# A change to a kernel

A Trainium2 kernel in raw Bass. Each change is traced through the code before it is run; then its result is given, and at the end why.

## The inputs

From the reference program:

~~~python
kernel_name = 'mk_conv_preact_d1_conv_nchw512_e91004'
_drawn_inputs = setup_inputs
def setup_inputs(seed: int = 0):
    np.random.seed(seed)
    _w = jnp.asarray
    def _rec_inputs():
        import jax
        import jax.numpy as jnp
        _gk = jax.random.key(seed)
        x = -7.109e-05 + 0.9999 * jax.random.normal(jax.random.fold_in(_gk, 1), (2, 512, 256, 256), jnp.float32)
        return x
    x = _rec_inputs()
    def _L0_conv_setup():
        import jax, jax.numpy as jnp
        import numpy as np
        B, C, H, W = (2, 512, 256, 256)
        EPS = 1e-05
        def _dwconv(x, k):
            return jax.lax.conv_general_dilated(x, k, window_strides=(1, 1), padding='VALID', dimension_numbers=('NCHW', 'OIHW', 'NCHW'), feature_group_count=x.shape[1])
        def _bn_relu(y, gamma, beta):
            m = jnp.mean(y, axis=(0, 2, 3), keepdims=True)
            v = jnp.var(y, axis=(0, 2, 3), keepdims=True)
            yn = (y - m) * jax.lax.rsqrt(v + EPS)
            return jax.nn.relu(yn * gamma.reshape(1, -1, 1, 1) + beta.reshape(1, -1, 1, 1))
        key = jax.random.key(seed)
        ks = jax.random.split(key, 11)
        inp = {'x': jax.random.normal(ks[0], (B, C, H, W), dtype=jnp.float32), 'w1': jax.random.normal(ks[1], (C, 1, H, 1), dtype=jnp.float32) * 0.05, 'w2': jax.random.normal(ks[2], (C, 1, 1, W), dtype=jnp.float32) * 0.05, 'g1': jax.random.uniform(ks[3], (C,), dtype=jnp.float32) + 0.5, 'b1': jax.random.normal(ks[4], (C,), dtype=jnp.float32) * 0.1, 'g2': jax.random.uniform(ks[5], (C,), dtype=jnp.float32) + 0.5, 'b2': jax.random.normal(ks[6], (C,), dtype=jnp.float32) * 0.1, 'lw1': jax.random.normal(ks[7], (2 * C, C), dtype=jnp.float32) * 0.02, 'lb1': jax.random.normal(ks[8], (2 * C,), dtype=jnp.float32) * 0.02, 'lw2': jax.random.normal(ks[9], (C, 2 * C), dtype=jnp.float32) * 0.02, 'lb2': jax.random.normal(ks[10], (C,), dtype=jnp.float32) * 0.02}
        return inp
    _L0_conv_all = _L0_conv_setup()
    _L0_conv_in = {k: v for k, v in _L0_conv_all.items() if k in ('w1', 'w2', 'g1', 'b1', 'g2', 'b2', 'lw1', 'lb1', 'lw2', 'lb2', )}
    del _L0_conv_all
    return {
        "x": x,
        "L0_conv_w1": _L0_conv_in["w1"],
        "L0_conv_w2": _L0_conv_in["w2"],
        "L0_conv_g1": _L0_conv_in["g1"],
        "L0_conv_b1": _L0_conv_in["b1"],
        "L0_conv_g2": _L0_conv_in["g2"],
        "L0_conv_b2": _L0_conv_in["b2"],
        "L0_conv_lw1": _L0_conv_in["lw1"],
        "L0_conv_lb1": _L0_conv_in["lb1"],
        "L0_conv_lw2": _L0_conv_in["lw2"],
        "L0_conv_lb2": _L0_conv_in["lb2"],
    }
def setup_inputs(seed=0):
    import zlib
    import numpy as np
    out = dict(_drawn_inputs(seed))
    spreads = {}
    factors = {'L0_conv_w1': 3.719,
     'L0_conv_w2': 181.262,
     'L0_conv_g1': 8.0,
     'L0_conv_b1': 17.115,
     'L0_conv_b2': 8.0,
     'L0_conv_lb1': 200.0,
     'L0_conv_lb2': 200.0,
     'L0_conv_g2': 8.0}
    for name, (base, spread) in spreads.items():
        noise = np.random.default_rng([zlib.crc32(name.encode()), seed]).standard_normal(out[name].shape)
        drawn = base * np.exp(spread * noise) if base else spread * noise
        out[name] = jnp.asarray(drawn.astype(out[name].dtype))
    for name, factor in factors.items():
        out[name] = (out[name] * factor).astype(out[name].dtype)
    return out
~~~

## The kernel

This version passes the check below. Parts that the changes do not touch are left out, as marked.

~~~python
import concourse.bass as bass
from concourse import mybir
from contextlib import ExitStack
P = 128
B, C, H, W = 2, 512, 256, 256
G = 32
CG = C // G
E = P // CG
JR = H // E
JH = JR // 2
UNITS = 2 * G
S = 9
HALF = JH * W
QG = 4
Q = G // QG
GB = P // CG
HID = 2 * C
HT = HID // P
CT = C // P
GROUP_N = CG * H * W
BN_N = B * W
EPS = 1e-5
POOL_ROWS = 3
DVE_ROWS = JH - POOL_ROWS
SET = 4
SETS = 4
LEFT = 32
FIRST = UNITS // 2
FG = G // 2
FQ = Q // 2
RING3 = 19
KEPT = 4
HELD = 5
REWORK = FIRST - KEPT
AHEAD = 3
LAST_ORDER = list(range(UNITS - HELD, UNITS)) + list(range(UNITS - HELD))
def slot_of(u, b):
    if u < RING3:
        return u % 3 + 4 * b
    if u < FIRST:
        return u % 4 + 4 * b
    if b == 0:
        return u % 4
    return 8 if u == UNITS - HELD else 4 + u % 2 + 2 * (u >= UNITS - 2)
def rework_slot(r):
    return (8, 6, 7)[r % AHEAD]
def last_slot(i):
    return (8 + i) % S if i < 1 or i % S == 0 else (3 + i % S) % 8
LOADS = [[] for _ in range(S)]
STORES = [[] for _ in range(S)]
for _u in range(FIRST):
    for _b in range(B):
        LOADS[slot_of(_u, _b)].append(("x", _u, _b))
for _u in range(FIRST, UNITS):
    for _b in range(B):
        LOADS[slot_of(_u, _b)].append(("x", _u, _b))
for _r in range(REWORK):
    LOADS[rework_slot(_r)].insert(len(LOADS[rework_slot(_r)]) - 1, ("re", _r))
    STORES[rework_slot(_r)].append(("re", _r))
for _u in range(FIRST - KEPT, UNITS):
    STORES[slot_of(_u, 0)].append(("x", _u, 0))
for _i in range(UNITS):
    if _i >= HELD:
        LOADS[last_slot(_i)].append(("last", _i))
    STORES[last_slot(_i)].append(("last", _i))
def landed(slot, key):
    return 16 * (LOADS[slot].index(key) + 1)
def written(slot, key):
    return 16 * (STORES[slot].index(key) + 1)
def conv_preact(nc, x, w1, w2, g1, b1, g2, b2, w2_rows, lw1, lb1, lw2, lb2, out):
    f32 = mybir.dt.float32
    bf16 = mybir.dt.bfloat16
    ALU = mybir.AluOpType
    ACT = mybir.ActivationFunctionType
    AX = mybir.AxisListType
    x_v = x.rearrange("b (g c) (e j) w -> g (c e) b (j w)", c=CG, e=E)
    out_v = out.rearrange("b (g c) (e j) w -> g (c e) b (j w)", c=CG, e=E)
    with ExitStack() as ctx:
        def sb(name, shape, dt=f32):
            return ctx.enter_context(nc.sbuf_tensor(name, shape, dt))
        def pb(name):
            return ctx.enter_context(nc.psum_tensor(name, [P, 512], f32))
        def sem(name):
            return ctx.enter_context(nc.semaphore(name))
# ... lines 85 to 88 left out
        w1_sb = sb("w1_sb", [P, G, JR])
        w2_c = sb("w2_c", [P, CT, W])
        w2_copy = sb("w2_copy", [P, 2, W])
        spread = sb("spread", [P, GB, P])
        prod = sb("prod", [P, B, POOL_ROWS, W])
        tree = sb("tree", [P, 2, B, POOL_ROWS, LEFT])
        mul_junk = sb("mul_junk", [P, 2, SET, W], mybir.dt.float8e5)
        sq_junk = sb("sq_junk", [P, HALF], mybir.dt.float8e5)
        mixed = sb("mixed", [P, CT, C])
        z = sb("z", [P, 2, B * W])
        w2_sb = z[:].rearrange("p i n -> p (i n)").rearrange("p (g j) -> p g j", g=G)
        prob = z[0:1, 0, :]
        own = sb("own", [P, CG])
        own2 = sb("own2", [P, 2, 2 * CG])
        fold4 = sb("fold4", [P, 32])
        sel = sb("sel", [P, 2, E, 2 * CG])
        ident = sb("ident", [P, P])
        sum_rows = sb("sum_rows", [P, 2, QG, CG])
        row_mask = sb("row_mask", [P, 2])
        share = sb("share", [P, 1])
        one = sb("one", [1, 1])
        minus_half = sb("minus_half", [P, QG * B + B])
        eps = sb("eps", [P, 2])
        y2s = sb("y2s", [P, 2 * QG, B, JR])
        affine_in = sb("affine_in", [P, 4, G])
        affine = sb("affine", [P, 2, 2, Q])
        lb1_sb = sb("lb1_sb", [P, HT])
        bias = sb("bias", [1, C])
        tap_part = sb("tap_part", [P, 2, G])
        tap_sum = sb("tap_sum", [P, 2, 2, Q // 2])
        y_part = sb("y_part", [P, 2, B * W])
        y_sum = sb("y_sum", [P, G, B])
        sq_sum = sb("sq_sum", [P, 2, G, B])
        nmean, var = sb("nmean", [P, QG * B + B]), sb("var", [P, QG * B + B])
        rstd_a = sb("rstd_a", [P, FQ, QG * B + B])
        nmr_a = sb("nmr_a", [P, FQ, QG * B + B])
        rstd_b = sb("rstd_b", [P, FG, 2 * B])
        nmr_b = sb("nmr_b", [P, FG, 2 * B])
        off = sb("off", [P, 2, B])
        bn_st = sb("bn_st", [P, 2, 6])
        bn_mv = sb("bn_mv", [P, 2, 2])
        bn_var = sb("bn_var", [P, 2])
        bn_rstd = sb("bn_rstd", [P, 2])
        bn_a = sb("bn_a", [P, 2])
        bn_m = sb("bn_m", [P, 2])
        bn_b = sb("bn_b", [P, 2])
        dots = sb("dots", [P, Q, B])
        neg_max = sb("neg_max", [1, 1])
        exp_sum = sb("exp_sum", [1, 1])
        prob_c = sb("prob_c", [P, CT])
        prob_g = sb("prob_g", [P, G])
        scale = sb("scale", [P, B, G])
        shift = sb("shift", [P, B, G])
        ps_w2 = [pb("ps_w2_0"), pb("ps_w2_1")]
        ps_part = [pb("ps_part0"), pb("ps_part1")]
        ps_y1 = pb("ps_y1")
        ps_y2 = pb("ps_y2")
        ps_m = pb("ps_m")
        ps_l = pb("ps_l")
        x_loaded = [sem(f"x_loaded{s}") for s in range(S)]
        x_stored = [sem(f"x_stored{s}") for s in range(S)]
        w1_loaded, w2_loaded, w2c_loaded, small_loaded = (
# ... lines 151 to 174 left out
        var_ready, rstd_ready = sem("var_ready"), sem("rstd_ready")
# ... lines 176 to 178 left out
        exp_asked, exp_done = sem("exp_asked"), sem("exp_done")
        prob_ready, prob_turned, prob_copied, prob_spread, prob_taken = (
            sem(n) for n in ("prob_ready", "prob_turned", "prob_copied", "prob_spread", "prob_taken"))
# ... lines 182 to 184 left out
        block = ctx.enter_context(nc.Block())
        def bc(ap, n):
            return ap.unsqueeze(len(ap.shape)).to_broadcast(list(ap.shape) + [n])
        def stage(q, n):
            return 16 * q + n
        def batch_of(g):
            return g // QG if g < FG else FQ + g - FG
        def quad_of_batch(k):
            if k < FQ:
                return k
            g = FG + k - FQ
            if g == G - 1:
                return Q - 1
            return g // QG - 1 if g % QG == 0 and g > FG else None
        def part_of(u):
            return slice((u % 2) * HALF, (u % 2 + 1) * HALF)
        @block.sync
        def _(sp):
            def free_of_statistics(u, b):
                sp.wait_ge(rows_done, SETS * (2 * u + b + 1))
                sp.wait_ge(squared, 2 * u + b + 1)
                if u < FIRST:
                    sp.wait_ge(multiplied, 2 * u + b + 1)
                sp.wait_ge(pe_read_x, u + 1)
            def load(u, b):
                s = slot_of(u, b)
                n = LOADS[s].index(("x", u, b))
                if n == 0 and s in (3, 7):
                    sp.wait_ge(mixed_copied, CT)
                    sp.wait_ge(bias_copied, 1)
                elif n:
                    before = LOADS[s][n - 1]
                    if before in STORES[s]:
                        sp.wait_ge(x_stored[s], written(s, before))
                    else:
                        free_of_statistics(before[1], before[2])
                sp.dma_start(xs[:, s, :], x_v[u // 2, :, b, part_of(u)]).then_inc(x_loaded[s], 16)
            def load_again(r):
                s = rework_slot(r)
                if r >= AHEAD:
                    sp.wait_ge(x_stored[s], written(s, ("re", r - AHEAD)))
                elif r:
                    free_of_statistics(FIRST - 3 + r, 1)
                sp.dma_start(xs[:, s, :], x_v[r // 2, :, 0, part_of(r)]).then_inc(x_loaded[s], 16)
# ... lines 229 to 235 left out
            for i, v in enumerate((g1, b1, g2, b2)):
                sp.dma_start(affine_in[:, i], v.unsqueeze(0).to_broadcast([GB, CG, G])).then_inc(small_loaded, 16)
            sp.dma_start(lb1_sb[:], lb1).then_inc(small_loaded, 16)
            sp.dma_start(bias[:], lb2).then_inc(small_loaded, 16)
# ... lines 240 to 243 left out
            sp.dma_start(lw2_sb, lw2.rearrange("(o p) c -> p o c", p=P)).then_inc(lw2_loaded, 16)
            for u in range(3, FIRST):
                for b in range(B):
                    load(u, b)
            load_again(0)
            load(FIRST, 1)
            load(FIRST + 1, 1)
            load_again(1)
            load_again(2)
            for i in range(0, KEPT, 2):
                u = FIRST - KEPT + i
                sp.wait_ge(scaled_first, i // 2 + 1)
                sp.dma_start(out_v[u // 2, :, 0, part_of(u)], xs[:, slot_of(u, 0), :]
                             ).then_inc(x_stored[slot_of(u, 0)], 16)
            for u in range(FIRST, UNITS):
                load(u, 0)
                if u >= FIRST + 2:
                    load(u, 1)
                if u - FIRST + AHEAD < REWORK:
                    load_again(u - FIRST + AHEAD)
            for i in range(HELD, UNITS):
                s, u = last_slot(i), LAST_ORDER[i]
                if i < S:
                    sp.wait_ge(x_stored[s], written(s, ("x", UNITS - S + i, 0)))
                else:
                    sp.wait_ge(x_stored[s], written(s, ("last", i - S)))
                sp.dma_start(xs[:, s, :], x_v[u // 2, :, 1, part_of(u)]).then_inc(x_loaded[s], 16)
            for s in range(S):
                sp.wait_ge(x_stored[s], 16 * len(STORES[s]))
        @block.gpsimd
        def _(pool):
            n = [0]
            def then_wait(ins):
                n[0] += 1
                ins.then_inc(pool_step, 1)
                pool.wait_ge(pool_step, n[0])
            def select(t, pattern, base, mult, op, fill):
                return nc.gpsimd.affine_select(out=t, in_=t, compare_op=op, fill=fill, base=base,
                                               pattern=pattern, channel_multiplier=mult)
            then_wait(nc.gpsimd.memset(spread[:], 0.0))
            then_wait(select(spread[:].rearrange("p g (c e) -> p g c e", e=E),
                             [[-CG, GB], [-1, CG], [0, E]], 0, 1, ALU.not_equal, 1.0))
            pool.sem_inc(masks_built, 1)
            then_wait(nc.gpsimd.memset(own[:], 1.0))
            then_wait(select(own[:], [[-E, CG]], 0, 1, ALU.is_ge, 0.0))
            then_wait(select(own[:], [[E, CG]], E - 1, -1, ALU.is_ge, 0.0))
            def build(g):
                qp = g // QG % 2
                if g % QG < 2:
                    nc.gpsimd.tensor_copy(taps[:, g % 2, :, CG * (1 - qp):CG * (2 - qp)],
                                          own[:].unsqueeze(1).to_broadcast([P, JR, CG]))
                nc.gpsimd.tensor_tensor(
                    taps[:, g % 2, :, CG * qp:CG * (qp + 1)], own[:].unsqueeze(1).to_broadcast([P, JR, CG]),
                    bc(w1_sb[:, g, :], CG), ALU.mult).then_inc(taps_ready, 1)
            pool.wait_ge(w1_loaded, 16)
            build(0)
            build(1)
            then_wait(nc.gpsimd.memset(own2[:], 0.0))
            then_wait(nc.gpsimd.tensor_copy(own2[:, 0, 0:CG], own[:]))
            then_wait(nc.gpsimd.tensor_copy(own2[:, 1, CG:2 * CG], own[:]))
            then_wait(nc.gpsimd.memset(ident[:], 0.0))
            then_wait(select(ident[:], [[-1, P]], 0, 1, ALU.not_equal, 1.0))
            then_wait(nc.gpsimd.memset(sum_rows[:], 0.0))
            then_wait(select(sum_rows[:], [[CG, 2], [-32, QG], [-1, CG]], -CG, 1, ALU.not_equal, 1.0 / GROUP_N))
            then_wait(nc.gpsimd.memset(share[:], 1.0 / GROUP_N))
            then_wait(nc.gpsimd.memset(one[:], 1.0))
            then_wait(nc.gpsimd.memset(fold4[:], 0.0))
            for a in range(4):
                then_wait(select(fold4[:], [[-1, 32]], -32 * a, 1, ALU.not_equal, 1.0))
            pool.sem_inc(masks_built, 1)
            def tree_unit(u):
                g = u // 2
                for b in range(B):
                    s = slot_of(u, b)
                    pool.wait_ge(x_loaded[s], landed(s, ("x", u, b)))
                    if b == 0:
                        pool.wait_ge(w2_copied, g + 1)
                        if u:
                            pool.wait_ge(tree_done, 2 * u)
                    nc.gpsimd.tensor_tensor(
                        prod[:, b], xs[:, s, DVE_ROWS * W:].rearrange("p (r w) -> p r w", w=W),
                        w2_copy[:, g % 2].unsqueeze(1).to_broadcast([P, POOL_ROWS, W]), ALU.mult
                    ).then_inc(multiplied, 1)
                for b in range(B):
                    pool.wait_ge(multiplied, 2 * u + b + 1)
                    nc.gpsimd.tensor_tensor(prod[:, b, :, 0:128], prod[:, b, :, 0:128], prod[:, b, :, 128:256],
                                            ALU.add).then_inc(added, 1)
                for b in range(B):
                    pool.wait_ge(added, 4 * u + b + 1)
                    nc.gpsimd.tensor_tensor(prod[:, b, :, 0:64], prod[:, b, :, 0:64], prod[:, b, :, 64:128],
                                            ALU.add).then_inc(added, 1)
                if u >= 2:
                    pool.wait_ge(y2_done, u - 1)
                for b in range(B):
                    pool.wait_ge(added, 4 * u + 2 + b + 1)
                    nc.gpsimd.tensor_tensor(tree[:, u % 2, b], prod[:, b, :, 0:32], prod[:, b, :, 32:64],
                                            ALU.add).then_inc(tree_done, 1)
            def group_factors(k):
                q = quad_of_batch(k)
                if k < FQ:
                    r, m, width = rstd_a[:, k], nmr_a[:, k], QG * B + B
                else:
                    r, m, width = rstd_b[:, k - FQ], nmr_b[:, k - FQ], (B if q is None else 2 * B)
                pool.wait_ge(var_ready, k + 1)
                then_wait(nc.gpsimd.tensor_tensor(r[:, 0:width], var[:, 0:width], minus_half[:, 0:width], ALU.pow))
                last = nc.gpsimd.tensor_tensor(m[:, 0:width], nmean[:, 0:width], r[:, 0:width], ALU.mult)
                last.then_inc(rstd_ready, 1)
                if q is not None:
                    pool.wait_ge(rstd_ready, k + 1)
                    if q:
                        pool.wait_ge(z_done, 4 * q)
                    nc.gpsimd.tensor_tensor(
                        off[:], m[:, width - B:width].unsqueeze(1).to_broadcast([P, 2, B]),
                        bc(tap_sum[:, q % 2, :, q // 2], B), ALU.mult).then_inc(off_ready, 1)
            def channel_factors(q):
                pool.wait_ge(bn_ready, q + 1)
                then_wait(nc.gpsimd.tensor_tensor(bn_var[:], bn_mv[:, :, 1], eps[:], ALU.add))
                then_wait(nc.gpsimd.tensor_tensor(bn_rstd[:], bn_var[:], minus_half[:, 0:2], ALU.pow))
                if q:
                    pool.wait_ge(relu_done, 2 * q)
                then_wait(nc.gpsimd.tensor_tensor(bn_a[:], bn_rstd[:], affine[:, :, 0, q], ALU.mult))
                then_wait(nc.gpsimd.tensor_tensor(bn_m[:], bn_mv[:, :, 0], bn_a[:], ALU.mult))
                nc.gpsimd.tensor_tensor(bn_b[:], affine[:, :, 1, q], bn_m[:], ALU.subtract).then_inc(affine_ready, 1)
            def setup(u):
                if u == 0:
                    then_wait(nc.gpsimd.memset(minus_half[:], -0.5))
                    then_wait(nc.gpsimd.memset(eps[:], EPS))
                if u == 1:
                    then_wait(nc.gpsimd.memset(sel[:], 0.0))
                    then_wait(select(sel[:], [[P, 2], [-1, E], [-E, 2 * CG]], 0, 1, ALU.not_equal, 1.0))
                if u == 2:
                    pool.wait_ge(small_loaded, 16 * 6)
                    by_quad = affine_in[:].rearrange("p i (h d a) -> p (i h) d a", d=2, a=QG)
                    then_wait(select(by_quad, [[0, 16], [-CG, 2], [-32, QG]], 0, 1, ALU.is_ge, 0.0))
                    then_wait(select(by_quad, [[0, 16], [CG, 2], [32, QG]], CG - 1, -1, ALU.is_ge, 0.0))
                    pool.sem_inc(masks_built, 1)
            for u in range(FIRST):
                tree_unit(u)
                setup(u)
                if u % 2 == 0 and u:
                    g = u // 2 + 1
                    pool.wait_ge(pe_read_x, 2 * (g - 1))
                    build(g)
                for q in range(FQ - 1):
# ... lines 388 to 393 left out
            for g in range(FG, G):
                if g + 1 < G:
                    pool.wait_ge(pe_read_x, 2 * g)
                    build(g + 1)
                if g % QG == 2 and g // QG - 1 >= FQ:
# ... lines 399 to 402 left out
        def _(pe):
            def spread_w2(g):
                if g >= 2:
                    pe.wait_ge(rows_done, SETS * 4 * (g - 1))
                    if g - 2 < FG:
                        pe.wait_ge(w2_copied, g - 1)
                nc.tensor.matmul(ps_w2[g % 2][:, 0:W], spread[:, g % GB, :], w2_c[:, g // GB, :],
                                 start=True, stop=True).then_inc(w2_ready, 1)
            def convolve(u):
                g, hf = u // 2, u % 2
                s = [slot_of(u, b) for b in range(B)]
                if hf == 0:
                    pe.wait_ge(taps_ready, g + 1)
                    if g >= 2:
                        pe.wait_ge(part_copied, 2 * (g - 1))
                for b in range(B):
                    pe.wait_ge(x_loaded[s[b]], landed(s[b], ("x", u, b)))
                for j in range(JH):
                    a = j % 4
                    last = nc.tensor.matmul(
                        ps_part[g % 2][32 * a:32 * a + 32, :], taps[:, g % 2, hf * JH + j, :],
                        xs[:, s[0]:s[1] + 1:s[1] - s[0], j * W:(j + 1) * W],
                        start=(hf == 0 and j < 4), stop=(hf == 1 and j >= JH - 4))
                last.then_inc(pe_read_x, 1)
            def fold_parts(g):
                q, a = g // QG, g % QG
                pe.wait_ge(part_copied, 2 * (g + 1))
                if a == 0 and q:
                    pe.wait_ge(z_done, 4 * q)
                    if q == FQ:
                        pe.wait_ge(prob_copied, 1)
                nc.tensor.matmul(ps_y1[32 * a:32 * a + 32, :], fold4[:], y_part[:, g % 2],
                                 start=True, stop=True).then_inc(folded, 1)
            def turn_rows(q):
                if q < FQ:
                    pe.wait_ge(y2_done, 2 * QG * (q + 1))
                else:
                    pe.wait_ge(rows_done, SETS * 4 * QG * (q + 1))
                if q:
                    pe.wait_ge(dots_ready, 2 * q)
                for e in range(E):
                    for a in range(QG):
                        last = nc.tensor.matmul(
                            ps_y2[32 * a:32 * a + 32, :].rearrange("p (b e j) -> p b e j", b=B, e=E)[:, :, e],
                            sel[:, q % 2, e, :], y2s[:, (QG * q + a) % (2 * QG)], start=True, stop=True)
                last.then_inc(y2_turned, 1)
            def moments(k):
                q = quad_of_batch(k)
                gs = slice(QG * k, QG * (k + 1)) if k < FQ else slice(FG + k - FQ, FG + k - FQ + 1)
                n = B * (gs.stop - gs.start)
                width = n if q is None else n + B
                pe.wait_ge(squared, 4 * gs.stop)
                pe.wait_ge(part_copied, 2 * gs.stop)
                if k:
                    pe.wait_ge(var_ready, k)
                if k == 0:
                    pe.wait_ge(masks_summed, 1)
                    pe.wait_ge(filter_copied, 1)
                    pe.wait_ge(lw1_copied, 2 * HT)
                if k == FQ:
                    pe.wait_ge(prob_taken, 1)
                d = (gs.start // QG) % 2
                nc.tensor.matmul(ps_m[:, 0:n], row_mask[:, d:d + 1].to_broadcast([P, P]), y_sum[:, gs],
                                 start=True, stop=True)
                for hf in range(2):
                    last = nc.tensor.matmul(ps_m[:, width:width + n], share[:].to_broadcast([P, P]),
                                            sq_sum[:, hf, gs], start=(hf == 0), stop=(hf == 1))
                if q is not None:
                    for a in range(QG):
                        rows, g = slice(32 * a, 32 * a + 32), QG * q + a
                        nc.tensor.matmul(ps_m[rows, n:width], row_mask[:, q % 2:q % 2 + 1].to_broadcast([P, 32]),
                                         y_sum[:, g], start=True, stop=True)
                        for hf in range(2):
                            last = nc.tensor.matmul(ps_m[rows, width + n:2 * width], share[:].to_broadcast([P, 32]),
                                                    sq_sum[:, hf, g], start=(hf == 0), stop=(hf == 1))
                last.then_inc(moments_ready, 1)
            def turn_lw1(o):
                if o:
                    pe.wait_ge(lw1_copied, 2 * o)
                for t in range(CT):
                    last = nc.tensor.transpose(ps_m[:, t * P:(t + 1) * P], lw1_sb[:, t, o, :], ident[:])
                last.then_inc(lw1_turned, 1)
            def mix(t, os):
                if t and os[0] == 0:
                    pe.wait_ge(mixed_copied, t)
                for o in os:
                    last = nc.tensor.matmul(
                        ps_l[:], lw1_sb[:, t, o, :], lw2_sb[:, o, :], start=(o == 0), stop=(o == HT - 1))
                if os[-1] == HT - 1:
                    last.then_inc(mixed_ready, 1)
            def biases():
                pe.wait_ge(mixed_copied, CT)
                pe.wait_ge(small_loaded, 16 * 6)
                for o in range(HT):
                    nc.tensor.matmul(ps_l[0:1, :], lb1_sb[:, o:o + 1], lw2_sb[:, o, :], start=(o == 0), stop=False)
                nc.tensor.matmul(ps_l[0:1, :], one[:], bias[:], start=False, stop=True).then_inc(bias_done, 1)
            def add_logits(q):
                row, h = q // FQ, q % FQ // 2
                if q % FQ == 0:
                    pe.wait_ge(bias_copied, 1)
                    if row:
                        pe.wait_ge(exp_done, row)
                    nc.tensor.matmul(ps_l[0:1, :], one[:], bias[:], start=True, stop=False)
                pe.wait_ge(dots_ready, 2 * (q + 1))
                for b in range(B):
                    last = nc.tensor.matmul(ps_l[0:1, :], dots[:, q, b:b + 1], mixed[:, B * h + b, :],
                                            start=False, stop=(q % FQ == FQ - 1 and b == B - 1))
                if q % FQ == FQ - 1:
                    last.then_inc(logits_ready, 1)
            def spread_prob(row):
                pe.wait_ge(prob_ready, row + 1)
                for t in range(CT):
                    last = nc.tensor.matmul(ps_y1[:, t:t + 1], prob[:, t * P:(t + 1) * P], one[:],
                                            start=True, stop=True)
                last.then_inc(prob_turned, 1)
                pe.wait_ge(prob_copied, row + 1)
                for gl in range(GB):
                    last = nc.tensor.matmul(ps_m[:, gl * CT:(gl + 1) * CT], spread[:, gl, :], prob_c[:],
                                            start=True, stop=True)
                last.then_inc(prob_spread, 1)
            def finish_row(row):
                q = FQ * (row + 1) - 1
                fold_parts(QG * (q + 1) - 1)
                moments(batch_of(QG * (q + 1) - 1))
                turn_rows(q)
                add_logits(q)
                spread_prob(row)
            pe.wait_ge(w2c_loaded, 16)
            pe.wait_ge(masks_built, 1)
            spread_w2(0)
            for u in range(UNITS):
                g, hf = u // 2, u % 2
                convolve(u)
                if hf == 0 and g + 1 < G:
                    spread_w2(g + 1)
                if u == 1:
                    pe.wait_ge(masks_built, 2)
                    pe.wait_ge(taps_summed, 1)
                    sums = tap_part[:].rearrange("p i (h d a) -> p i h d a", d=2, a=QG)
                    for d in range(2):
                        for a in range(QG):
                            last = nc.tensor.matmul(ps_m[32 * a:32 * a + 32, 8 * d:8 * d + 8], own2[:, d],
                                                    sums[:, :, :, d, a], start=True, stop=True)
                    last.then_inc(filter_sums, 1)
                if 2 <= u <= 5:
                    if u == 2:
                        pe.wait_ge(lw1_loaded, 16)
                        pe.wait_ge(filter_copied, 1)
                    turn_lw1(2 * u - 4)
                    turn_lw1(2 * u - 3)
                if 6 <= u <= 13:
                    if u == 6:
                        pe.wait_ge(lw2_loaded, 16)
                        pe.wait_ge(lw1_copied, 2 * HT)
                    mix((u - 6) // 2, range(4 * ((u - 6) % 2), 4 * ((u - 6) % 2) + 4))
                if u == 14:
                    biases()
                if hf == 0 and g % QG == 2:
                    fold_parts(g - 2)
                if hf and g:
                    if g % QG != 1 and g != FG:
                        fold_parts(g - 1)
                    if g >= FG and g < G - 1:
                        moments(batch_of(g))
                    if g % QG == 0 and g != FG:
                        turn_rows(g // QG - 1)
                        if g < FG:
                            moments(batch_of(g - 1))
                    if g % QG == 3 and g >= 7 and g != FG + 3:
                        add_logits(g // QG - 1)
                if u == FIRST - 1:
                    finish_row(0)
            finish_row(1)
        @block.scalar
        def _(act):
            def square(u, b):
                s = slot_of(u, b)
                act.wait_ge(x_loaded[s], landed(s, ("x", u, b)))
                if u or b:
                    act.wait_ge(squared, 2 * u + b)
                nc.scalar.activation(sq_junk[:], xs[:, s, :], ACT.Square,
                                     accum_out=sq_sum[:, u % 2, u // 2, b:b + 1], saturate=False).then_inc(squared, 1)
            def copy_w2(g):
                act.wait_ge(w2_ready, g + 1)
                if g >= 2:
                    act.wait_ge(multiplied, 4 * (g - 1))
                nc.scalar.activation(w2_copy[:, g % 2], ps_w2[g % 2][:, 0:W], ACT.Identity
                                     ).then_inc(w2_copied, 1)
            def copy_parts(g):
                act.wait_ge(pe_read_x, 2 * (g + 1))
                if g >= 2:
                    act.wait_ge(folded, g - 1)
                for b in range(B):
                    nc.scalar.activation(y_part[:, g % 2, b * W:(b + 1) * W], ps_part[g % 2][:, b * W:(b + 1) * W],
                                         ACT.Identity, accum_out=y_sum[:, g, b:b + 1]).then_inc(part_copied, 1)
            def copy_lw1(o):
                act.wait_ge(lw1_turned, o + 1)
                for d in range(2):
                    nc.scalar.activation(
                        lw1_sb[:, :, o, :].rearrange("p t (a d c) -> p d t a c", d=2, a=QG)[:, d],
                        ps_m[:].rearrange("p (t d a c) -> p d t a c", t=CT, d=2, a=QG)[:, d], ACT.Identity
                    ).then_inc(lw1_copied, 1)
            def copy_mixed(t):
                act.wait_ge(mixed_ready, t + 1)
                nc.scalar.activation(mixed[:, t, :], ps_l[:], ACT.Identity).then_inc(mixed_copied, 1)
            def copy_bias():
                act.wait_ge(bias_done, 1)
                nc.scalar.activation(bias[:], ps_l[0:1, :], ACT.Identity).then_inc(bias_copied, 1)
            def normalise(q):
                r = rstd_a[:, q, QG * B:] if q < FQ else rstd_b[
# ... lines 613 to 624 left out
            def rectify(q):
                act.wait_ge(affine_ready, q + 1)
                for i, to in enumerate((z[:, 0], ps_y2[:])):
                    nc.scalar.activation(to, z[:, i], ACT.Relu, scale=bn_a[:, i:i + 1],
                                         bias=bn_b[:, i:i + 1]).then_inc(relu_done, 1)
            def exponential(row):
                act.wait_ge(exp_asked, row + 1)
                nc.scalar.activation(prob, ps_l[0:1, :], ACT.Exp, bias=neg_max[:], accum_out=exp_sum[:]
                                     ).then_inc(exp_done, 1)
            def scaled_by_act(s, g, done, count):
                nc.scalar.activation(xs[:, s, :], xs[:, s, :], ACT.Identity,
                                     scale=scale[:, 0, g:g + 1], bias=shift[:, 0, g:g + 1]).then_inc(done, 1)
                act.wait_ge(done, count)
            def store(u, b, s):
                act.dma_start(out_v[u // 2, :, b, part_of(u)], xs[:, s, :]).then_inc(x_stored[s], 16)
            def rework(r):
                s = rework_slot(r)
                act.wait_ge(x_loaded[s], landed(s, ("re", r)))
                scaled_by_act(s, r // 2, reworked, r + 1)
                store(r, 0, s)
            def store_first(u):
                act.wait_ge(scaled_first, u - FIRST + 1 + KEPT // 2)
                store(u, 0, slot_of(u, 0))
            copy_w2(0)
            for u in range(FIRST):
                for b in range(B):
# ... lines 651 to 661 left out
                    for q in range(FQ - 1):
                        if 2 * u + b == stage(q, 23):
                            normalise(q)
                        if 2 * u + b == stage(q, 27):
                            rectify(q)
            copy_parts(FG - 1)
            normalise(FQ - 1)
            rectify(FQ - 1)
            exponential(0)
            act.wait_ge(coefs_ready, 1)
            for i in range(1, KEPT, 2):
                u = FIRST - KEPT + i
                scaled_by_act(slot_of(u, 0), u // 2, scaled_kept, i // 2 + 1)
                store(u, 0, slot_of(u, 0))
            for r in range(AHEAD):
                rework(r)
            for u in range(FIRST, UNITS):
                for b in range(B):
                    square(u, b)
                    if b == 0 and u % 2 == 0 and u > FIRST:
                        store_first(u - 2)
                        store_first(u - 1)
                    if b == 0 and u > FIRST and u - FIRST - 1 + AHEAD < REWORK:
                        rework(u - FIRST - 1 + AHEAD)
                    if b and u % 2:
                        copy_parts(u // 2)
                    for q in range(FQ, Q - 1):
                        if 2 * u + b == stage(q, 23):
                            normalise(q)
                        if 2 * u + b == stage(q, 27):
                            rectify(q)
            normalise(Q - 1)
            store_first(UNITS - 2)
            rectify(Q - 1)
            store_first(UNITS - 1)
            exponential(1)
            for i, u in enumerate(LAST_ORDER):
                act.wait_ge(scaled_last, i + 1)
                store(u, 1, last_slot(i))
        @block.vector
        def _(dve):
            n = [0]
            def then_wait(ins):
                n[0] += 1
                ins.then_inc(dve_step, 1)
                dve.wait_ge(dve_step, n[0])
            def setup(h):
                if h == 1:
                    dve.wait_ge(w1_loaded, 16)
                    dve.wait_ge(w2_loaded, 16)
                    for i, w in enumerate((w1_sb[:], w2_sb)):
                        last = nc.vector.tensor_reduce(tap_part[:, i], w, AX.X, ALU.add)
                    last.then_inc(taps_summed, 1)
                if h == 3:
                    dve.wait_ge(filter_sums, 1)
                    nc.vector.tensor_copy(tap_sum[:].rearrange("p d i h -> p (d i h)"), ps_m[:, 0:2 * Q]
                                          ).then_inc(filter_copied, 1)
                if h == 6:
                    dve.wait_ge(masks_built, 3)
                    nc.vector.tensor_reduce(row_mask[:], sum_rows[:].rearrange("p d a c -> p d (a c)"), AX.X, ALU.add)
                    nc.vector.tensor_reduce(
                        affine[:].rearrange("p i k q -> p (i k q)"),
                        affine_in[:].rearrange("p i (q a) -> p (i q) a", a=QG), AX.X, ALU.add
                    ).then_inc(masks_summed, 1)
            sets = [0]
            def multiply_rows(u, b):
                g, s = u // 2, slot_of(u, b)
                dve.wait_ge(x_loaded[s], landed(s, ("x", u, b)))
                if u % 2 == 0 and b == 0:
                    if g < FG:
                        dve.wait_ge(w2_copied, g + 1)
                    else:
                        dve.wait_ge(w2_ready, g + 1)
                    if g % QG == 0 and g >= 2 * QG:
                        dve.wait_ge(y2_turned, g // QG - 1)
                rows = DVE_ROWS if u < FIRST else JH
                for first in range(0, rows, SET):
                    if sets[0] >= 2:
                        dve.wait_ge(rows_done, sets[0] - 1)
                    for j in range(first, min(first + SET, rows)):
                        row = (u % 2) * JH + j
                        last = nc.vector.scalar_tensor_tensor(
                            out=mul_junk[:, sets[0] % 2, j - first, :], in0=xs[:, s, j * W:(j + 1) * W], scalar=1.0, saturate=False,
                            in1=ps_w2[g % 2][:, 0:W], op0=ALU.mult, op1=ALU.mult,
# ... lines 746 to 748 left out
            def finish_rows(u):
                first = (u % 2) * JH + DVE_ROWS
                dve.wait_ge(tree_done, 2 * (u + 1))
                nc.vector.tensor_reduce(y2s[:, u // 2 % (2 * QG), :, first:first + POOL_ROWS], tree[:, u % 2],
                                        AX.X, ALU.add).then_inc(y2_done, 1)
            def group_moments(k):
                if k < FQ:
# ... lines 756 to 759 left out
                if k:
                    dve.wait_ge(rstd_ready, k)
                then_wait(nc.vector.tensor_scalar(nmean[:, 0:width], ps_m[:, 0:width], -1.0, None, ALU.mult))
                then_wait(nc.vector.scalar_tensor_tensor(
                    out=var[:, 0:width], in0=ps_m[:, 0:width], scalar=1.0, in1=nmean[:, 0:width],
                    op0=ALU.mult, op1=ALU.mult))
                then_wait(nc.vector.tensor_tensor(ps_m[:, 64:64 + width], ps_m[:, width:2 * width], var[:, 0:width],
                                                  ALU.add))
                nc.vector.tensor_scalar(var[:, 0:width], ps_m[:, 64:64 + width], 0.0, EPS, ALU.max, ALU.add
                                        ).then_inc(var_ready, 1)
            def channel_moments(q):
                if q:
                    dve.wait_ge(affine_ready, q)
                for i in range(2):
                    dve.wait_ge(z_done, 4 * q + 2 * (i + 1))
                    last = nc.vector.bn_stats(bn_st[:, i], z[:, i])
                then_wait(last)
                for i in range(2):
                    last = nc.vector.bn_aggr(bn_mv[:, i], bn_st[:, i])
                last.then_inc(bn_ready, 1)
            def dot_products(q):
                dve.wait_ge(relu_done, 2 * (q + 1))
                for b in range(B):
                    nc.vector.scalar_tensor_tensor(
                        out=z[:, 1, b * W:(b + 1) * W], in0=z[:, 0, b * W:(b + 1) * W], scalar=1.0,
                        in1=ps_y2[:, b * W:(b + 1) * W], op0=ALU.mult, op1=ALU.mult,
                        accum_out=dots[:, q, b:b + 1]).then_inc(dots_ready, 1)
            def softmax(row):
                dve.wait_ge(logits_ready, row + 1)
                then_wait(nc.vector.reduce_max(neg_max[:], ps_l[0:1, :], AX.X))
                nc.vector.tensor_scalar(neg_max[:], neg_max[:], -1.0, None, ALU.mult).then_inc(exp_asked, 1)
                dve.wait_ge(exp_done, row + 1)
                then_wait(nc.vector.reciprocal(exp_sum[:], exp_sum[:]))
                nc.vector.tensor_scalar(prob, prob, exp_sum[:], None, ALU.mult).then_inc(prob_ready, 1)
                dve.wait_ge(prob_turned, row + 1)
                nc.vector.tensor_copy(prob_c[:], ps_y1[:, 0:CT]).then_inc(prob_copied, 1)
                dve.wait_ge(prob_spread, row + 1)
            p_of_group = ps_m[:, 0:G].rearrange("p (l t) -> p t l", t=CT)
            def coefficients_first_half(row):
                p_a = p_of_group[:, 0:CT // 2].rearrange("p t (q a) -> p t q a", a=QG)
                views = [t[:, row, 0:FG].rearrange("p (t q a) -> p t q a", t=CT // 2, a=QG) for t in (scale, shift)]
                facts = [t[:, :, row:QG * B:B].rearrange("p (t q) a -> p t q a", t=CT // 2) for t in (rstd_a, nmr_a)]
                for t in range(CT // 2):
                    nc.vector.tensor_tensor(views[0][:, t], facts[0][:, t], p_a[:, t], ALU.mult)
                    last = nc.vector.tensor_tensor(views[1][:, t], facts[1][:, t], p_a[:, t], ALU.mult)
                return last
            def coefficients_second_half(row):
                views = [t[:, row, FG:].rearrange("p (t l) -> p t l", l=GB) for t in (scale, shift)]
                facts = [t[:, :, row].rearrange("p (t l) -> p t l", l=GB) for t in (rstd_b, nmr_b)]
                nc.vector.tensor_tensor(views[0], facts[0], p_of_group[:, CT // 2:], ALU.mult)
                return nc.vector.tensor_tensor(views[1], facts[1], p_of_group[:, CT // 2:], ALU.mult)
            def scaled_by_dve(s, b, g):
                return nc.vector.tensor_scalar(xs[:, s, :], xs[:, s, :], scale[:, b, g:g + 1], shift[:, b, g:g + 1],
                                               ALU.mult, ALU.add)
            def coefficients_of_group(g):
                dve.wait_ge(rstd_ready, batch_of(g) + 1)
                k = g - FG
                nc.vector.tensor_scalar(scale[:, 0, g:g + 1], rstd_b[:, k, 0:1], prob_g[:, g:g + 1], 1.0,
                                        ALU.mult, ALU.add)
                then_wait(nc.vector.tensor_scalar(shift[:, 0, g:g + 1], nmr_b[:, k, 0:1], prob_g[:, g:g + 1], None,
                                                  ALU.mult))
            def scale_first(u):
                scaled_by_dve(slot_of(u, 0), 0, u // 2).then_inc(scaled_first, 1)
# ... lines 823 to 840 left out
            then_wait(coefficients_first_half(0))
            nc.vector.tensor_scalar(scale[:, 0, 0:FG], scale[:, 0, 0:FG], 1.0, None, ALU.add).then_inc(coefs_ready, 1)
            nc.vector.tensor_copy(prob_g[:].rearrange("p (t l) -> p t l", l=GB), p_of_group).then_inc(prob_taken, 1)
            dve.wait_ge(coefs_ready, 1)
            for i in range(0, KEPT, 2):
# ... lines 846 to 869 left out
            then_wait(coefficients_second_half(1))
            then_wait(nc.vector.tensor_scalar(scale[:, 1], scale[:, 1], 1.0, None, ALU.add))
            for i, u in enumerate(LAST_ORDER):
                s = last_slot(i)
# ... lines 874 to 876 left out
def kernel(**inputs):
# ... lines 878 to 881 left out
    def by_partition(w):
        return w.reshape(G, CG, E, -1).transpose(1, 2, 0, 3).reshape(P, G, -1)
# ... lines 884 to 894 left out
    for name, v in laid.items():
        arrays[f"in_{name}"] = np.ascontiguousarray(v)
        args.append(nc.dram_tensor(f"in_{name}", v.shape, mybir.dt.from_np(v.dtype), kind="ExternalInput").ap())
    out = nc.dram_tensor("out_0", (B, C, H, W), mybir.dt.float32, kind="ExternalOutput").ap()
# ... lines 899 to 902 left out
~~~

## The check

Each version is built for the chip and then run in the instruction-level simulator with its race detector on. The run must end, and the outputs must be finite and agree with the reference within bounds. A version can fail by a data race, a semaphore race, a deadlock, NaN or inf, wrong values, a read of memory that it has not written, or a refusal by the build. The simulator fills memory that was never written with NaN and refuses most reads of bytes that still belong to an earlier tile. The race detector takes semaphore waits and drains, with what follows from them, as order. Queue order serves between TensorE's matmuls and transposes, except in the row-tile case below; on another engine it does not order a compute instruction's write after an earlier compute instruction's read, whatever the distance. It also counts as data races, when nothing orders them, two engines on one PSUM bank and 32-partition quadrant, reads included; two matmuls from different row tiles of one tiling mode into one bank and quadrant; and two Pool instructions in which different Q7 cores both read or both write the same 16 partitions, the cores being counted from each operand's start partition. A wait on an engine's compute instruction covers its earlier compute instructions. Most reads of SBUF or PSUM bytes last written under another tensor's name are refused, padding included.

## Change 1, to the kernel above

~~~diff
--- before.py
+++ after.py
@@ -33,6 +33,7 @@
 HELD = 5
 REWORK = FIRST - KEPT
 AHEAD = 3
+REWORK_AT = [u for u in range(FIRST + 1, UNITS - 4) if u not in (FIRST + 9, FIRST + 18)]
 LAST_ORDER = list(range(UNITS - HELD, UNITS)) + list(range(UNITS - HELD))
 def slot_of(u, b):
     if u < RING3:
@@ -41,11 +42,11 @@
         return u % 4 + 4 * b
     if b == 0:
         return u % 4
-    return 8 if u == UNITS - HELD else 4 + u % 2 + 2 * (u >= UNITS - 2)
+    return 8 if u == UNITS - 3 else 4 + u % 2 + 2 * (u >= UNITS - 2)
 def rework_slot(r):
     return (8, 6, 7)[r % AHEAD]
 def last_slot(i):
-    return (8 + i) % S if i < 1 or i % S == 0 else (3 + i % S) % 8
+    return (5, 4, 8, 6, 7, 0, 1, 2, 3)[i % S]
 LOADS = [[] for _ in range(S)]
 STORES = [[] for _ in range(S)]
 for _u in range(FIRST):
@@ -109,6 +110,8 @@
         one = sb("one", [1, 1])
         minus_half = sb("minus_half", [P, QG * B + B])
         eps = sb("eps", [P, 2])
+        same = sb("same", [P, P])
+        block_mask = sb("block_mask", [P, GB])
         y2s = sb("y2s", [P, 2 * QG, B, JR])
         affine_in = sb("affine_in", [P, 4, G])
         affine = sb("affine", [P, 2, 2, Q])
@@ -135,7 +138,7 @@
         dots = sb("dots", [P, Q, B])
         neg_max = sb("neg_max", [1, 1])
         exp_sum = sb("exp_sum", [1, 1])
-        prob_c = sb("prob_c", [P, CT])
+        prob_m = sb("prob_m", [P, GB, CT])
         prob_g = sb("prob_g", [P, G])
         scale = sb("scale", [P, B, G])
         shift = sb("shift", [P, B, G])
@@ -259,8 +262,8 @@
                 load(u, 0)
                 if u >= FIRST + 2:
                     load(u, 1)
-                if u - FIRST + AHEAD < REWORK:
-                    load_again(u - FIRST + AHEAD)
+                if u + 1 in REWORK_AT:
+                    load_again(AHEAD + REWORK_AT.index(u + 1))
             for i in range(HELD, UNITS):
                 s, u = last_slot(i), LAST_ORDER[i]
                 if i < S:
@@ -345,16 +348,24 @@
                 else:
                     r, m, width = rstd_b[:, k - FQ], nmr_b[:, k - FQ], (B if q is None else 2 * B)
                 pool.wait_ge(var_ready, k + 1)
-                then_wait(nc.gpsimd.tensor_tensor(r[:, 0:width], var[:, 0:width], minus_half[:, 0:width], ALU.pow))
-                last = nc.gpsimd.tensor_tensor(m[:, 0:width], nmean[:, 0:width], r[:, 0:width], ALU.mult)
-                last.then_inc(rstd_ready, 1)
-                if q is not None:
-                    pool.wait_ge(rstd_ready, k + 1)
+                def factors(cols):
+                    then_wait(nc.gpsimd.tensor_tensor(r[:, cols], var[:, cols], minus_half[:, cols], ALU.pow))
+                    return nc.gpsimd.tensor_tensor(m[:, cols], nmean[:, cols], r[:, cols], ALU.mult)
+                def offsets():
                     if q:
                         pool.wait_ge(z_done, 4 * q)
                     nc.gpsimd.tensor_tensor(
                         off[:], m[:, width - B:width].unsqueeze(1).to_broadcast([P, 2, B]),
                         bc(tap_sum[:, q % 2, :, q // 2], B), ALU.mult).then_inc(off_ready, 1)
+                if k < FQ:
+                    then_wait(factors(slice(width - B, width)))
+                    offsets()
+                    factors(slice(0, width - B)).then_inc(rstd_ready, 1)
+                else:
+                    factors(slice(0, width)).then_inc(rstd_ready, 1)
+                    if q is not None:
+                        pool.wait_ge(rstd_ready, k + 1)
+                        offsets()
             def channel_factors(q):
                 pool.wait_ge(bn_ready, q + 1)
                 then_wait(nc.gpsimd.tensor_tensor(bn_var[:], bn_mv[:, :, 1], eps[:], ALU.add))
@@ -368,6 +379,9 @@
                 if u == 0:
                     then_wait(nc.gpsimd.memset(minus_half[:], -0.5))
                     then_wait(nc.gpsimd.memset(eps[:], EPS))
+                    then_wait(nc.gpsimd.memset(block_mask[:], 1.0))
+                    then_wait(select(block_mask[:], [[-CG, GB]], 0, 1, ALU.is_ge, 0.0))
+                    then_wait(select(block_mask[:], [[CG, GB]], CG - 1, -1, ALU.is_ge, 0.0))
                 if u == 1:
                     then_wait(nc.gpsimd.memset(sel[:], 0.0))
                     then_wait(select(sel[:], [[P, 2], [-1, E], [-E, 2 * CG]], 0, 1, ALU.not_equal, 1.0))
@@ -512,14 +526,12 @@
             def spread_prob(row):
                 pe.wait_ge(prob_ready, row + 1)
                 for t in range(CT):
-                    last = nc.tensor.matmul(ps_y1[:, t:t + 1], prob[:, t * P:(t + 1) * P], one[:],
+                    last = nc.tensor.matmul(ps_y1[:, t:t + 1], prob[:, t * P:(t + 1) * P], exp_sum[:],
                                             start=True, stop=True)
                 last.then_inc(prob_turned, 1)
                 pe.wait_ge(prob_copied, row + 1)
-                for gl in range(GB):
-                    last = nc.tensor.matmul(ps_m[:, gl * CT:(gl + 1) * CT], spread[:, gl, :], prob_c[:],
-                                            start=True, stop=True)
-                last.then_inc(prob_spread, 1)
+                nc.tensor.matmul(ps_m[:, 0:G], same[:], prob_m[:].rearrange("p l t -> p (l t)"),
+                                 start=True, stop=True).then_inc(prob_spread, 1)
             def finish_row(row):
                 q = FQ * (row + 1) - 1
                 fold_parts(QG * (q + 1) - 1)
@@ -535,6 +547,8 @@
                 convolve(u)
                 if hf == 0 and g + 1 < G:
                     spread_w2(g + 1)
+                if hf == 0 and g % QG == 3 and g >= 7 and g != FG + 3:
+                    add_logits(g // QG - 1)
                 if u == 1:
                     pe.wait_ge(masks_built, 2)
                     pe.wait_ge(taps_summed, 1)
@@ -568,8 +582,6 @@
                         turn_rows(g // QG - 1)
                         if g < FG:
                             moments(batch_of(g - 1))
-                    if g % QG == 3 and g >= 7 and g != FG + 3:
-                        add_logits(g // QG - 1)
                 if u == FIRST - 1:
                     finish_row(0)
             finish_row(1)
@@ -681,8 +693,8 @@
                     if b == 0 and u % 2 == 0 and u > FIRST:
                         store_first(u - 2)
                         store_first(u - 1)
-                    if b == 0 and u > FIRST and u - FIRST - 1 + AHEAD < REWORK:
-                        rework(u - FIRST - 1 + AHEAD)
+                    if b == 0 and u in REWORK_AT:
+                        rework(AHEAD + REWORK_AT.index(u))
                     if b and u % 2:
                         copy_parts(u // 2)
                     for q in range(FQ, Q - 1):
@@ -718,6 +730,7 @@
                                           ).then_inc(filter_copied, 1)
                 if h == 6:
                     dve.wait_ge(masks_built, 3)
+                    nc.vector.tensor_reduce(same[:], spread[:].rearrange("p l m -> p m l"), AX.X, ALU.add)
                     nc.vector.tensor_reduce(row_mask[:], sum_rows[:].rearrange("p d a c -> p d (a c)"), AX.X, ALU.add)
                     nc.vector.tensor_reduce(
                         affine[:].rearrange("p i k q -> p (i k q)"),
@@ -786,13 +799,12 @@
                         accum_out=dots[:, q, b:b + 1]).then_inc(dots_ready, 1)
             def softmax(row):
                 dve.wait_ge(logits_ready, row + 1)
-                then_wait(nc.vector.reduce_max(neg_max[:], ps_l[0:1, :], AX.X))
-                nc.vector.tensor_scalar(neg_max[:], neg_max[:], -1.0, None, ALU.mult).then_inc(exp_asked, 1)
+                nc.vector.reduce_max(neg_max[:], ps_l[0:1, :], AX.X, negate=True).then_inc(exp_asked, 1)
                 dve.wait_ge(exp_done, row + 1)
-                then_wait(nc.vector.reciprocal(exp_sum[:], exp_sum[:]))
-                nc.vector.tensor_scalar(prob, prob, exp_sum[:], None, ALU.mult).then_inc(prob_ready, 1)
+                nc.vector.reciprocal(exp_sum[:], exp_sum[:]).then_inc(prob_ready, 1)
                 dve.wait_ge(prob_turned, row + 1)
-                nc.vector.tensor_copy(prob_c[:], ps_y1[:, 0:CT]).then_inc(prob_copied, 1)
+                nc.vector.tensor_tensor(prob_m[:], ps_y1[:, 0:CT].unsqueeze(1).to_broadcast([P, GB, CT]),
+                                        bc(block_mask[:], CT), ALU.mult).then_inc(prob_copied, 1)
                 dve.wait_ge(prob_spread, row + 1)
             p_of_group = ps_m[:, 0:G].rearrange("p (l t) -> p t l", t=CT)
             def coefficients_first_half(row):
~~~

### Trace

1. Inventory, in diff order.
 - `REWORK_AT`: list of units for reworks.
 - `slot_of`, `last_slot`: slots 4 to 8 for units 59 to 63, and the order of the last ring.
 - `same` [P, P], `block_mask` [P, GB] and `prob_m` [P, GB, CT] are added; `prob_c` goes. That is 512 + 32 + 128 - 16 bytes per partition.
 - SP and ACT: `load_again` and `rework` follow `REWORK_AT`.
 - `group_factors`: for k < FQ the last B columns and `off` come first, then the rest, with `rstd_ready` last.
 - Pool `setup(0)`: builds `block_mask`.
 - `spread_prob`: `exp_sum` is the moving operand, and one matmul writes `ps_m[:, 0:G]`.
 - PE loop: `add_logits` moves from hf = 1 to hf = 0, directly after `spread_w2`.
 - DVE `setup(6)`: `same`. `softmax`: `negate=True`, no scaling of `prob`, `prob_m`.

2. Does the list have as many places as reworks? FIRST = 32 and UNITS = 64, so the range is 33 to 59, 27 values, less 41 and 50: 25. REWORK = 28 and AHEAD = 3 leave 25 as well. r = 3 falls at u = 33, r = 11 at u = 42, and r = 27 at u = 59. The SP loads r one unit before.

3. Do the slots agree? Units 59, 60, 61, 62, 63 with b = 1 take 5, 4, 8, 6, 7. `last_slot` gives 5, 4, 8, 6, 7 for i = 0 to 4 and 0, 1, 2, 3 for i = 5 to 8. The wait for `("x", UNITS - S + i, 0)` names units 60 to 63, in slots 0 to 3. `LOADS[8]` holds re 0, 3, ..., 27 and then ("x", 61, 1). The SP issues re 27 in its u = 58 trip and (61, 1) in its u = 61 trip, the same order. (61, 1) waits for the store of re 27, which ACT issues at u = 59. The slice for u = 61 is `xs[:, 1:9:7]`, slots 1 and 8. This agrees.

4. `group_factors`, k = 0: width = 10. Columns 8:10 get r and m, each with `then_wait`; `off` reads m columns 8:10; then columns 0:8 follow and `rstd_ready` rises. DVE overwrites `nmean` and `var` only after `rstd_ready`, and that wait covers the earlier Pool instructions. Could `coefficients_first_half(0)` read columns 0:8 of k = 3 too early, now that `off_ready` precedes them? Its chain passes `logits_ready`, `dots_ready`, `relu_done` and `affine_ready`. The last is raised by `channel_factors(3)`, which needs `bn_ready`, hence the z made with this `off`, so it sits behind `group_factors(3)` on Pool. The wait on it covers the writes. Part of `normalise` is left out, but whichever of the two semaphores it uses, the r it reads is already written.

5. Probability path. `spread[p, l, m]` is 1 where p = 16l + m//8, so `same[p, m]` is 1 where p % 16 = m//8. `block_mask[p, l]` is 1 where 16l <= p < 16l + 16. The product gives row 16l + m//8 of `ps_y1` at column (l, t), what the old eight matmuls gave. `same` is written before the instruction that raises `masks_summed`, which PE awaits in `moments(0)`. `block_mask` is complete before the third `masks_built`, which DVE awaits. The multiply on DVE has one PSUM input, which is legal.

6. `exp_sum`: ACT writes it, DVE inverts it after `exp_done`, and PE reads it after `prob_ready`. Row 1's Exp waits for `exp_asked` 2, which DVE raises after its wait on `prob_turned` 1, so PE's read comes first. Without the scaling, `prob` has only ACT as writer, and PE's wait reaches it through DVE. The division now happens in the matmul. No fault here.

7. The moved `add_logits`, values by hand. The condition is `hf == 0 and g % QG == 3 and g >= 7 and g != FG + 3`. First trip: g = 7, u = 14, q = 0. Old place: g = 7, hf = 1, u = 15. Middle trip: g = 23, u = 46, q = 4. Last: g = 31, u = 62, q = 6.

8. What does `add_logits(0)` wait for? With q = 0, `q % FQ == 0` holds, so it runs `pe.wait_ge(bias_copied, 1)` before anything else. `bias_copied` is raised only in `copy_bias`: `act.wait_ge(bias_done, 1)`, then the activation with `.then_inc(bias_copied, 1)`. `bias_done` is raised only in `biases()`, by the last matmul there. Where is `biases()` called? Only at `if u == 14: biases()`.

9. Order on PE in the u = 14 trip: `convolve(14)`, `spread_w2(8)`, then the new `add_logits(0)`. The `u == 1`, `2 <= u <= 5` and `6 <= u <= 13` branches do not apply, and `biases()` comes after them. PE therefore stops at `bias_copied >= 1` while the only matmul that leads to that increment is later in its own stream. A wait blocks the stream that holds it. The value is 0 and nothing else raises it. In the old text the call stood at u = 15, one trip after `biases()`, which closed the chain.

10. Could another path raise it? The left-out ACT lines place the call to `copy_bias`, but wherever it is, its first line needs `bias_done`. The SP's loads into slots 3 and 7 also wait for `bias_copied`, and they starve as well: `slot_of(19, 0)` = 3. So SP, then DVE, Pool and ACT run dry.

11. Remaining trips: at u = 46 the `dots_ready` wait needs `rectify(4)` at stage 91, u = 45, b = 1 on ACT, which lies before unit 46. No further cycle shows in the printed lines. The place of `dot_products` on DVE is left out.

12. Weighing. The slot tables, the split factors and the folded softmax hold on the printed lines. The call at u = 14 ahead of `biases()` is a self-wait of PE through ACT, on every schedule, and is met long before any output is stored. The forecast is a hang with PE at `bias_copied`.

Verdict before the run: it deadlocks (chance of passing: 2 in 100).

### Result

The version deadlocked.

~~~text
DeadlockException: Deadlock detected!
simulate(): machine quiescent with 18 timeline(s) still parked — deadlock:
  Core 0: ACT waits for PE, PE waits for ACT.
  Core 0: ACT is stuck at I-3881 (Activation, kernel.py:622): bias_done (Sem148) is 0 and must be >= 1. PE I-2179 (Matmult, kernel.py:512) would add 1, but comes 12 instructions after I-2165, where PE is stuck.
  Core 0: PE is stuck at I-2165 (Matmult, kernel.py:519): bias_copied (Sem149) is 0 and must be >= 1. ACT I-3881 (Activation, kernel.py:622) would add 1, but ACT is stuck at it.
  Core 0: SP is stuck at I-222 (EventSemaphore, just before kernel.py:224): squared (Sem139) is 30 and must be >= 31. ACT I-3884 (Activation, kernel.py:595) would add 1, but comes 2 instructions after I-3881, where ACT is stuck; 97 more instructions would add to it.
  Core 0: DVE is stuck at I-5338 (EventSemaphore, just before kernel.py:756): w2_copied (Sem133) is 8 and must be >= 9. ACT I-3887 (Activation, kernel.py:601) would add 1, but comes 4 instructions after I-3881, where ACT is stuck; 7 more instructions would add to it.
  Core 0: PL is stuck at I-1157 (EventSemaphore, just before kernel.py:326): w2_copied (Sem133) is 8 and must be >= 9. ACT
~~~

## Trying a fix

Steps 8 to 10 found it: PE holds at line 519 for `bias_copied`, while `biases()`, whose last matmul at line 512 raises `bias_done` for ACT at line 622, comes later in that trip. The repair must issue `biases()` before `add_logits(0)`. The PL line is cut.

~~~diff
--- before.py
+++ after.py
@@ -548,6 +548,4 @@
                 if hf == 0 and g + 1 < G:
                     spread_w2(g + 1)
-                if hf == 0 and g % QG == 3 and g >= 7 and g != FG + 3:
-                    add_logits(g // QG - 1)
                 if u == 1:
                     pe.wait_ge(masks_built, 2)
@@ -572,4 +570,6 @@
                 if u == 14:
                     biases()
+                if hf == 0 and g % QG == 3 and g >= 7 and g != FG + 3:
+                    add_logits(g // QG - 1)
                 if hf == 0 and g % QG == 2:
                     fold_parts(g - 2)
~~~

At u = 14 `biases()` now raises `bias_done`, ACT copies and PE passes; ACT already stands in `copy_bias`. The other five calls fall in trips where no branch between the two places applies, so they keep their place in PE's stream. No storage or count changes. The risk is `dots_ready` for units 14 to 62, since the place of `dot_products` is left out, and races behind the hang. DVE had already reached its wait for `w2_copied` 9, so passing is likely. Chance of passing: 82 in 100.

The patched version passed the check.

The pass confirms the order: in the first trip `biases()` goes out before the call that waits for its copy, and the unseen place of `dot_products`, which the forecast named as a risk, closes no cycle. The patched version was not run on a chip. The patch cures the fault and keeps all six loop calls at hf = 0. What it gives up is the place directly after `spread_w2`, and only in program text for the five later calls.

## Why change 1 failed

The rule is that a wait cannot be met by an increment that depends, even through another engine, on a later instruction of the waiting engine's own stream. It comes from the code and the message. Before the change, the first loop call stood at u = 15, one trip after `biases()`, and that order kept the wait behind its cause; the patch shows that a place after `biases()` in the same trip is enough.

A chip would hang too: TensorE's matmuls start and complete in program order, and the Trainium skill's page on debugging hangs names an unsatisfiable set of semaphore waits as a usual cause.

The trace in hindsight. The forecast before the first run was right, and steps 8 and 9 decided it. Step 10 is false in how the other engines stop: ACT does not run dry after SP, DVE and Pool but parks first, in `copy_bias`. SP stops at `squared` >= 31, the wait of `load(18, 0)` on unit 15, before it reaches the slot 3 load of unit 19, and DVE and Pool stop on `w2_copied`, not for want of loads. The cycle of steps 8 and 9 is untouched by this. Step 10 left the call of `copy_bias` open; the message shows ACT parked in it. The patched version keeps the other hunks, so its pass bears out in the simulator the slot tables, the split `group_factors`, the folded softmax and, for step 11, the unseen place of `dot_products`; none of these hunks was run alone.

To carry over. When a call is moved earlier in one engine's stream, list each wait inside it and follow its increment back through the other engines; if the chain passes through an instruction of the same stream, check that this instruction still comes before the wait in every trip that makes the call.
